# A change to a kernel

A Trainium2 kernel in Tile for eight cores. Each change is traced through the code before it is run; then its result is given, and at the end why.

## The reference

~~~python
import numpy as np
import jax
import jax.numpy as jnp
def _softmax(x, axis=-1):
    return jax.nn.softmax(x, axis=axis)
def _gelu(x):
    return jax.nn.gelu(x, approximate=True)
def _silu(x):
    return jax.nn.silu(x)
def _sigmoid(x):
    return jax.nn.sigmoid(x)
def _layernorm(x, axis=-1, eps=1e-05):
    m = jnp.mean(x, axis=axis, keepdims=True)
    v = jnp.var(x, axis=axis, keepdims=True)
    return (x - m) / jnp.sqrt(v + eps)
def _scatter_add(tgt, idx, src, axis=0):
    return tgt.at[idx].add(src)
def _segment_sum(src, seg, n):
    return jax.ops.segment_sum(src, seg, n)
kernel_name = 'mk_xattn_ffn_d1_seqx_r2_393e41'
def setup_float32(seed: int=0):
    np.random.seed(seed)
    _w = jnp.asarray
    def _rec_inputs():
        import jax
        import jax.numpy as jnp
        _rk = jax.random.key(0)
        x = -0.0003929 + 0.9999 * jax.random.normal(jax.random.fold_in(_rk, 1), (32, 512, 512), jnp.float32)
        _lenS = 512 - jax.random.randint(jax.random.fold_in(_rk, 7), (32,), 0, max(1, 512 // 4) + 1, jnp.int32)
        _lenS2 = 512 - jax.random.randint(jax.random.fold_in(_rk, 8), (32,), 0, max(1, 512 // 4) + 1, jnp.int32)
        _ctx_1024P = jax.random.normal(jax.random.fold_in(_rk, 11), (32, 16, 512), jnp.float32)
        _ctx_1024c = jax.random.dirichlet(jax.random.fold_in(_rk, 511), 0.3 * jnp.ones((16,), jnp.float32), (32, 512))
        _ctx_1024t = jnp.einsum('bsk,bkd->bsd', _ctx_1024c, _ctx_1024P)
        _ctx_1024t = _ctx_1024t * jax.lax.rsqrt(jnp.mean(jnp.square(_ctx_1024t)) + 1e-12) * 0.953939
        ctx_1024 = -1.52775e-05 + 0.999936 * (_ctx_1024t + 0.3 * jax.random.normal(jax.random.fold_in(_rk, 611), (32, 512, 512), jnp.float32))
        return (x, ctx_1024)
    x, ctx_1024 = _rec_inputs()
    def _L0_xattn_setup():
        import jax, jax.numpy as jnp
        import numpy as np
        DIM = 512
        key = jax.random.key(0)
        k1, k2, k3, k4 = jax.random.split(key, 4)
        decoder_states = jax.random.normal(k1, (32, 256, DIM), dtype=jnp.float32)
        encoder_states = jax.random.normal(k2, (32, 512, DIM), dtype=jnp.float32)
        bound = 1.0 / np.sqrt(2 * DIM)
        mlp_weight = jax.random.uniform(k3, (1, 2 * DIM), minval=-bound, maxval=bound, dtype=jnp.float32)
        mlp_bias = jax.random.uniform(k4, (1,), minval=-bound, maxval=bound, dtype=jnp.float32)
        return {'decoder_states': decoder_states, 'encoder_states': encoder_states, 'step': 0, 'mlp_weight': mlp_weight, 'mlp_bias': mlp_bias}
    _L0_xattn_all = _L0_xattn_setup()
    _L0_xattn_in = {k: v for k, v in _L0_xattn_all.items() if k in ('mlp_weight', 'mlp_bias')}
    del _L0_xattn_all
    def _L0_ffn_setup():
        import jax, jax.numpy as jnp
        import numpy as np
        B, S, H, E = (2, 4096, 512, 8)
        SCALE = 0.5
        key = jax.random.key(0)
        k1, k2 = jax.random.split(key)
        x = jax.random.normal(k1, (B, S, H), dtype=jnp.float32)
        gate_w = jax.random.normal(k2, (E, H), dtype=jnp.float32) * 0.02
        coeff = SCALE * (1.0 + 0.05 * jnp.arange(E, dtype=jnp.float32))
        expert_w = coeff[:, None, None] * jnp.eye(H, dtype=jnp.float32)
        return {'x': x, 'gate_w': gate_w, 'expert_w': expert_w}
    _L0_ffn_all = _L0_ffn_setup()
    _L0_ffn_in = {k: v for k, v in _L0_ffn_all.items() if k in ('gate_w', 'expert_w')}
    del _L0_ffn_all
    return {'x': x, 'ctx_1024': ctx_1024, 'L0_xattn_mlp_weight': _L0_xattn_in['mlp_weight'], 'L0_xattn_mlp_bias': _L0_xattn_in['mlp_bias'], 'L0_ffn_gate_w': _L0_ffn_in['gate_w'], 'L0_ffn_expert_w': _L0_ffn_in['expert_w']}
def reference_float32(x, ctx_1024, L0_xattn_mlp_weight, L0_xattn_mlp_bias, L0_ffn_gate_w, L0_ffn_expert_w):
    import jax
    import jax.numpy as jnp
    def _L0_xattn_ref(decoder_states, encoder_states, step, mlp_weight, mlp_bias):
        import jax, jax.numpy as jnp
        import numpy as np
        DIM = 512
        w = mlp_weight[0]
        w_enc, w_dec = (w[:DIM], w[DIM:])
        enc_proj = encoder_states @ w_enc
        dec_proj = decoder_states @ w_dec
        attn = dec_proj[:, :, None] + enc_proj[:, None, :] + mlp_bias[0]
        return attn
    def _L0_ffn_ref(x, gate_w, expert_w):
        import jax, jax.numpy as jnp
        import numpy as np
        B, S, H, E = (2, 4096, 512, 8)
        SCALE = 0.5
        scores = jnp.einsum('bsh,eh->bse', x, gate_w)
        chosen = jnp.argmax(scores, axis=-1)
        onehot = jax.nn.one_hot(chosen, gate_w.shape[0], dtype=x.dtype)
        expert_out = jnp.einsum('bsh,efh->bsef', x, expert_w)
        return x + jnp.einsum('bsef,bse->bsf', expert_out, onehot)
    x = x + _L0_xattn_ref(_layernorm(x, axis=-1), ctx_1024, 0, L0_xattn_mlp_weight, L0_xattn_mlp_bias)
    x = x + _L0_ffn_ref(_layernorm(x, axis=-1), L0_ffn_gate_w, L0_ffn_expert_w)
    return x
_drawn_inputs = setup_float32
def setup_float32(seed=0):
    import zlib
    import numpy as np
    out = dict(_drawn_inputs(seed))
    spreads = {}
    factors = {}
    for name, (base, spread) in spreads.items():
        noise = np.random.default_rng([zlib.crc32(name.encode()), seed]).standard_normal(out[name].shape)
        drawn = base * np.exp(spread * noise) if base else spread * noise
        out[name] = jnp.asarray(drawn.astype(out[name].dtype))
    for name, factor in factors.items():
        out[name] = (out[name] * factor).astype(out[name].dtype)
    return out
def setup_inputs():
    return {k: jnp.asarray(v).astype(jnp.bfloat16) for k, v in setup_float32(0).items()}
def reference(**inputs):
    out = reference_float32(**{k: v.astype(jnp.float32) for k, v in inputs.items()})
    return jax.tree.map(lambda v: v.astype(jnp.bfloat16), out)
~~~

## The kernel

This version passes the check below.

~~~python
import concourse.bass as bass
import concourse.tile as tile
from concourse import mybir
from concourse.libnrt import logical_to_physical_core_id, get_dma_mask_from_physical, PhysicalAddress
ALU = mybir.AluOpType
AF = mybir.ActivationFunctionType
AX = mybir.AxisListType
def input_shard_spec():
    s = (("core_a", "core_b", "hbm"), None, None)
    return {"x": s, "ctx_1024": s}
NB = 4
def route(arm):
    base = arm.logical - arm.logical % 8
    dst = logical_to_physical_core_id(base, arm.node_id_4, trn_type="TRN2")
    mask = get_dma_mask_from_physical(arm.pa.phys, dst)
    return PhysicalAddress.from_phys(dst).pnc, arm.pa.rid, mask
def kernel(tc, ins, outs):
    nc = tc.nc
    bf = mybir.dt.bfloat16
    f32 = mybir.dt.float32
    x, ctx = ins["x"], ins["ctx_1024"]
    gw, ew = ins["L0_ffn_gate_w"], ins["L0_ffn_expert_w"]
    mw, mb = ins["L0_xattn_mlp_weight"], ins["L0_xattn_mlp_bias"]
    out = outs[0]
    ET = mybir.EngineType
    with tc.sbuf_pool(name="sb", bufs=1) as sb, tc.sbuf_pool(name="wk", bufs=2) as wk:
        recv = [sb.tile([128, 7, 4 * 512], bf, name=f"recv{j}") for j in range(2)]
        mine = [sb.tile([128, 4, 512], bf, name=f"mine{j}") for j in range(NB)]
        ident = sb.tile([128, 128], bf, name="ident")
        nc.gpsimd.memset(ident[:], 0.0)
        nc.gpsimd.affine_select(out=ident[:], in_=ident[:], compare_op=ALU.not_equal, fill=1.0, base=0, pattern=[[-1, 128]], channel_multiplier=1)
        ones = sb.tile([128, 128], bf, name="ones")
        nc.vector.memset(ones[:], 1.0)
        eps = sb.tile([128, 1], f32, name="eps")
        nc.vector.memset(eps[:], 1e-5)
        wenc = sb.tile([128, 512], bf, name="wenc")
        wdec = sb.tile([128, 512], bf, name="wdec")
        bias = sb.tile([128, 1], bf, name="bias")
        nc.scalar.dma_start(out=wenc[:], in_=mw[0:1, 0:512].broadcast_to([128, 512]))
        nc.scalar.dma_start(out=wdec[:], in_=mw[0:1, 512:1024].broadcast_to([128, 512]))
        nc.scalar.dma_start(out=bias[:], in_=mb.rearrange("(a b) -> a b", a=1).broadcast_to([128, 1]))
        g9 = sb.tile([9, 512], bf, name="g9")
        nc.scalar.dma_start(out=g9[0:8, :], in_=gw[:, :])
        nc.scalar.dma_start(out=g9[8:9, :], in_=mw[0:1, 512:1024])
        wsum = sb.tile([128, 1], f32, name="wsum")
        nc.vector.reduce_sum(out=wsum[:], in_=wdec[:], axis=AX.X)
        wp = sb.tile([128, 512], bf, name="wp")
        wm = sb.tile([128, 1], f32, name="wm")
        nc.vector.tensor_scalar(out=wm[:], in0=wsum[:], scalar1=-1.0 / 512, scalar2=None, op0=ALU.mult)
        nc.vector.tensor_scalar(out=wp[:], in0=wdec[:], scalar1=wm[:], scalar2=None, op0=ALU.add)
        WT = sb.tile([128, 8, 4, 512], bf, name="WT")
        gT = sb.tile([128, 4, 9], bf, name="gT")
        wp_T = None
        xts, cts = [], []
        for b in range(NB):
            xt = sb.tile([128, 4, 512], bf, name=f"xt{b}")
            xts.append(xt)
        nc.sync.dma_start(out=xts[0][:], in_=x[0].rearrange("(p r) h -> p r h", r=4))
        recv_all = recv
        with tc.psum_pool(name="ptr", bufs=2) as ptr, tc.psum_pool(name="pz", bufs=3) as pz, tc.psum_pool(name="psm", bufs=1) as psm:
            wpg = sb.tile([1, 512], bf, name="wpg")
            gp = ptr.tile([128, 4, 128], bf, name="tp")
            for c in range(4):
                nc.tensor.transpose(gp[:, c, 0:9], g9[0:9, 128 * c:128 * c + 128], ident[0:9, 0:9])
            nc.vector.tensor_copy(out=gT[:], in_=gp[:, :, 0:9])
            nc.vector.tensor_scalar(out=gT[:, :, 8:9], in0=gT[:, :, 8:9], scalar1=wm[:], scalar2=None, op0=ALU.add)
            for e in range(8):
                wl = wk.tile([128, 4, 512], bf, name="wl")
                nc.scalar.dma_start(out=wl[:], in_=ew[e].rearrange("(c p) h -> p c h", p=128))
                for hc in range(4):
                    tp = ptr.tile([128, 4, 128], bf, name="tp")
                    for fc in range(4):
                        nc.tensor.transpose(tp[:, fc, :], wl[:, fc, 128 * hc:128 * hc + 128], ident[:])
                    if hc % 2 == 0:
                        nc.vector.tensor_copy(out=WT[:, e, hc, :], in_=tp[:].rearrange("p a b -> p (a b)"))
                    else:
                        nc.scalar.copy(out=WT[:, e, hc, :], in_=tp[:].rearrange("p a b -> p (a b)"))
            for b in range(NB):
                xt = xts[b]
                if b:
                    nc.sync.dma_start(out=xt[:], in_=x[b].rearrange("(p r) h -> p r h", r=4))
                ct = wk.tile([128, 4, 512], bf, name="ct")
                nc.sync.dma_start(out=ct[:], in_=ctx[b].rearrange("(r p) h -> p r h", p=128))
                prod = wk.tile([128, 4, 512], bf, name="prod")
                nc.vector.tensor_tensor(out=prod[:], in0=ct[:], in1=wenc[:].unsqueeze(1).broadcast_to([128, 4, 512]), op=ALU.mult)
                ep = pz.tile([128, 512], f32, name="z")
                for r in range(4):
                    for hc in range(4):
                        nc.tensor.matmul(out=ep[:, 128 * r:128 * r + 128], lhsT=prod[:, r, 128 * hc:128 * hc + 128], rhs=ident[:], start=(hc == 0), stop=(hc == 3))
                es = wk.tile([128, 512], bf, name="es")
                nc.scalar.copy(out=es[:], in_=ep[:])
                eb = pz.tile([128, 512], f32, name="z")
                nc.tensor.matmul(out=eb[:], lhsT=ones[:], rhs=es[:], start=True, stop=True)
                E = wk.tile([128, 512], bf, name="E")
                esum = wk.tile([128, 2], f32, name="esum")
                nc.scalar.activation(out=E[:], in_=eb[:], func=AF.Copy, accum_out=esum[:, 0:1])
                junk = wk.tile([128, 512], bf, name="junk")
                nc.vector.scalar_tensor_tensor(out=junk[:], in0=E[:], scalar=1.0, in1=wp[:], op0=ALU.mult, op1=ALU.mult, accum_out=esum[:, 1:2])
                u = wk.tile([128, 4, 512], bf, name="u")
                n = wk.tile([128, 4, 512], bf, name="n")
                v = wk.tile([128, 4, 512], f32, name="v")
                nT = wk.tile([128, 4, 512], bf, name="nT")
                st = wk.tile([128, 4, 6], f32, name="st")
                mv = wk.tile([128, 4, 2], f32, name="mv")
                sx = wk.tile([128, 4], f32, name="sx")
                for r in range(4):
                    nc.vector.tensor_tensor(out=u[:, r], in0=xt[:, r], in1=E[:], op=ALU.add)
                    nc.vector.bn_stats(out=st[:, r], in_=u[:, r])
                    nc.vector.bn_aggr(out=mv[:, r], in_=st[:, r])
                    j2 = wk.tile([128, 512], bf, name="j2")
                    nc.scalar.activation(out=j2[:], in_=xt[:, r], func=AF.Square, accum_out=sx[:, r:r + 1])
                mu, var = mv[:, :, 0], mv[:, :, 1]
                rstd = wk.tile([128, 4], f32, name="rstd")
                std = wk.tile([128, 4], f32, name="std")
                nc.scalar.activation(out=std[:], in_=var, func=AF.Sqrt, bias=eps[:])
                nc.vector.reciprocal(out=rstd[:], in_=std[:])
                mx = wk.tile([128, 4], f32, name="mx")
                em = wk.tile([128, 1], f32, name="em")
                nc.vector.tensor_scalar(out=em[:], in0=esum[:, 0:1], scalar1=1.0 / 512, scalar2=None, op0=ALU.mult)
                nc.vector.tensor_scalar(out=mx[:], in0=mu, scalar1=em[:], scalar2=None, op0=ALU.subtract)
                m2 = wk.tile([128, 4], f32, name="m2")
                nc.vector.tensor_tensor(out=m2[:], in0=mx[:], in1=mx[:], op=ALU.mult)
                vx = wk.tile([128, 4], f32, name="vx")
                nc.vector.scalar_tensor_tensor(out=vx[:], in0=sx[:], scalar=1.0 / 512, in1=m2[:], op0=ALU.mult, op1=ALU.subtract)
                rx = wk.tile([128, 4], f32, name="rx")
                nc.scalar.activation(out=rx[:], in_=vx[:], func=AF.Sqrt, bias=eps[:])
                nc.vector.reciprocal(out=rx[:], in_=rx[:])
                sc = psm.tile([128, 4, 16], f32, name="sc")
                for r in range(4):
                    nc.vector.tensor_scalar(out=n[:, r], in0=u[:, r], scalar1=mv[:, r, 0:1], scalar2=rstd[:, r:r + 1], op0=ALU.subtract, op1=ALU.mult)
                    tp = ptr.tile([128, 4, 128], bf, name="tp")
                    for hc in range(4):
                        nc.tensor.transpose(tp[:, hc, :], n[:, r, 128 * hc:128 * hc + 128], ident[:])
                    nc.vector.tensor_copy(out=nT[:, :, 128 * r:128 * r + 128], in_=tp[:])
                    for hc in range(4):
                        nc.tensor.matmul(out=sc[:, r, 0:9], lhsT=nT[:, hc, 128 * r:128 * r + 128], rhs=gT[:, hc, :], start=(hc == 0), stop=(hc == 3))
                c0 = wk.tile([128, 4], f32, name="c0")
                nc.vector.tensor_tensor(out=c0[:], in0=sc[:, :, 8], in1=std[:], op=ALU.mult)
                nc.vector.tensor_scalar(out=c0[:], in0=c0[:], scalar1=esum[:, 1:2], scalar2=None, op0=ALU.subtract)
                nc.vector.tensor_tensor(out=c0[:], in0=c0[:], in1=rx[:], op=ALU.mult)
                c1 = wk.tile([128, 4], f32, name="c1")
                nc.vector.tensor_tensor(out=c1[:], in0=mu, in1=rstd[:], op=ALU.mult)
                nc.vector.tensor_tensor(out=c0[:], in0=c0[:], in1=c1[:], op=ALU.subtract)
                bi = wk.tile([128, 1], f32, name="bi")
                nc.vector.tensor_copy(out=bi[:], in_=bias[:])
                nc.vector.tensor_scalar(out=c0[:], in0=c0[:], scalar1=bi[:], scalar2=None, op0=ALU.add)
                r1 = wk.tile([128, 4], f32, name="r1")
                nc.vector.tensor_scalar(out=r1[:], in0=rstd[:], scalar1=1.0, scalar2=None, op0=ALU.add)
                mxs = wk.tile([128, 4], f32, name="mxs")
                nc.vector.reduce_max(out=mxs[:], in_=sc[:, :, 0:8], axis=AX.X)
                key = wk.tile([128, 4, 8], f32, name="key")
                nc.vector.tensor_tensor(out=key[:], in0=sc[:, :, 0:8], in1=mxs[:].unsqueeze(2).broadcast_to([128, 4, 8]), op=ALU.is_ge)
                wt8 = wk.tile([128, 8], f32, name="wt8")
                for e in range(8):
                    nc.gpsimd.memset(wt8[:, e:e + 1], 8.0 - e)
                nc.vector.tensor_tensor(out=key[:], in0=key[:], in1=wt8[:].unsqueeze(1).broadcast_to([128, 4, 8]), op=ALU.mult)
                nc.vector.reduce_max(out=mxs[:], in_=key[:], axis=AX.X)
                oh = wk.tile([128, 4, 8], f32, name="oh")
                nc.vector.tensor_tensor(out=oh[:], in0=key[:], in1=mxs[:].unsqueeze(2).broadcast_to([128, 4, 8]), op=ALU.is_equal)
                for r in range(4):
                    acc = v[:, r]
                    nc.vector.tensor_scalar(out=acc, in0=u[:, r], scalar1=r1[:, r:r + 1], scalar2=c0[:, r:r + 1], op0=ALU.mult, op1=ALU.add)
                    for e in range(8):
                        z = pz.tile([128, 512], f32, name="z")
                        for hc in range(4):
                            nc.tensor.matmul(out=z[:], lhsT=nT[:, hc, 128 * r:128 * r + 128], rhs=WT[:, e, hc, :], start=(hc == 0), stop=(hc == 3))
                        o = acc if e < 7 else mine[b][:, r]
                        nc.vector.scalar_tensor_tensor(out=o, in0=z[:], scalar=oh[:, r, e:e + 1], in1=acc, op0=ALU.mult, op1=ALU.add)
        for h in range(2):
            with tc.collective(replica_groups=[list(range(8))], shared_outs=[r[:] for r in recv], sems=2, alternate_barrier_sems=True) as cc:
                for arm in tc.SwitchCoreId([ET.Pool, ET.SP], n=256):
                    rk = arm.logical % 8
                    pid, rid, mask = route(arm)
                    if rk == 0:
                        cc.wait_entry_barrier(synchronizes=[rr[:] for rr in recv])
                        for q in range(2):
                            j = 2 * h + q
                            cc.wait_inc(cc.sems[q], 3 * 16 + 4 * 8, acquire=[recv[q][:]])
                            nc.sync.dma_start(out=out[j].rearrange("(p r) h -> p r h", p=128), in_=mine[j][:])
                            for k in range(7):
                                nc.sync.dma_start(out=out[4 * (k + 1) + j].rearrange("(p r) h -> p r h", p=128), in_=recv[q][:, k].rearrange("p (r h) -> p r h", r=4))
                    else:
                        for q in range(2):
                            j = 2 * h + q
                            cc.remote_dma(recv[q][:, rk - 1, :], mine[j][:].rearrange("p r h -> p (r h)"), remote_sem=cc.sems[q], pid=pid, routing_id=rid, dma_engine_mask=mask)
~~~

## The check

Each version is built for the chip and then run in the instruction-level simulator with its race detector on. The run must end, and the outputs must be finite and agree with the reference within bounds. A version can fail by a data race, a semaphore race, a deadlock, NaN or inf, wrong values, a read of memory that it has not written, or a refusal by the build. The simulator fills memory that was never written with NaN and refuses most reads of bytes that still belong to an earlier tile. Tile gives a tile its slot at its first write; tiles of one tag take their slots in the order in which the code first writes them, while other ready work may be reordered; a deadlock over slots is found when the kernel is built.

## Change 1, to the kernel above

~~~diff
--- before.py
+++ after.py
@@ -5,10 +5,15 @@
 ALU = mybir.AluOpType
 AF = mybir.ActivationFunctionType
 AX = mybir.AxisListType
+NB = 4
+NSTAT = 8
+NOVER = 7
+NU = NSTAT + NOVER
+NS = 64 * NU
+BIG = 8388608.0
 def input_shard_spec():
     s = (("core_a", "core_b", "hbm"), None, None)
     return {"x": s, "ctx_1024": s}
-NB = 4
 def route(arm):
     base = arm.logical - arm.logical % 8
     dst = logical_to_physical_core_id(base, arm.node_id_4, trn_type="TRN2")
@@ -18,168 +23,302 @@
     nc = tc.nc
     bf = mybir.dt.bfloat16
     f32 = mybir.dt.float32
+    i32 = mybir.dt.int32
+    u32 = mybir.dt.uint32
+    u16 = mybir.dt.uint16
+    ET = mybir.EngineType
     x, ctx = ins["x"], ins["ctx_1024"]
     gw, ew = ins["L0_ffn_gate_w"], ins["L0_ffn_expert_w"]
     mw, mb = ins["L0_xattn_mlp_weight"], ins["L0_xattn_mlp_bias"]
     out = outs[0]
-    ET = mybir.EngineType
-    with tc.sbuf_pool(name="sb", bufs=1) as sb, tc.sbuf_pool(name="wk", bufs=2) as wk:
+    V, S, G, T = nc.vector, nc.scalar, nc.gpsimd, nc.tensor
+    def words(ap):
+        return ap.rearrange("p a b -> p (a b)").bitcast(u32)
+    with tc.sbuf_pool(name="sb", bufs=1) as sb, tc.sbuf_pool(name="wk", bufs=2) as wk, tc.sbuf_pool(name="wo", bufs=5) as wop, \
+            tc.psum_pool(name="ptr", bufs=2) as ptr, tc.psum_pool(name="pz", bufs=2) as pz, \
+            tc.psum_pool(name="po", bufs=2) as po, tc.psum_pool(name="psm", bufs=2) as psm:
         recv = [sb.tile([128, 7, 4 * 512], bf, name=f"recv{j}") for j in range(2)]
-        mine = [sb.tile([128, 4, 512], bf, name=f"mine{j}") for j in range(NB)]
-        ident = sb.tile([128, 128], bf, name="ident")
-        nc.gpsimd.memset(ident[:], 0.0)
-        nc.gpsimd.affine_select(out=ident[:], in_=ident[:], compare_op=ALU.not_equal, fill=1.0, base=0, pattern=[[-1, 128]], channel_multiplier=1)
-        ones = sb.tile([128, 128], bf, name="ones")
-        nc.vector.memset(ones[:], 1.0)
-        eps = sb.tile([128, 1], f32, name="eps")
-        nc.vector.memset(eps[:], 1e-5)
+        xs_ = [sb.tile([128, 4, 512], bf, name=f"xt{b}") for b in range(NB)]
+        cs_ = [sb.tile([128, 4, 512], bf, name=f"ct{b}") for b in range(NB)]
+        WT = sb.tile([128, 8, 4, 512], bf, name="WT")
+        def load(b):
+            nc.sync.dma_start(out=cs_[b][:], in_=ctx[b].rearrange("(r p) h -> p r h", p=128))
+            nc.sync.dma_start(out=xs_[b][:], in_=x[b].rearrange("(p r) h -> p r h", r=4))
         wenc = sb.tile([128, 512], bf, name="wenc")
         wdec = sb.tile([128, 512], bf, name="wdec")
         bias = sb.tile([128, 1], bf, name="bias")
-        nc.scalar.dma_start(out=wenc[:], in_=mw[0:1, 0:512].broadcast_to([128, 512]))
-        nc.scalar.dma_start(out=wdec[:], in_=mw[0:1, 512:1024].broadcast_to([128, 512]))
-        nc.scalar.dma_start(out=bias[:], in_=mb.rearrange("(a b) -> a b", a=1).broadcast_to([128, 1]))
         g9 = sb.tile([9, 512], bf, name="g9")
-        nc.scalar.dma_start(out=g9[0:8, :], in_=gw[:, :])
-        nc.scalar.dma_start(out=g9[8:9, :], in_=mw[0:1, 512:1024])
-        wsum = sb.tile([128, 1], f32, name="wsum")
-        nc.vector.reduce_sum(out=wsum[:], in_=wdec[:], axis=AX.X)
+        nc.sync.dma_start(out=wenc[:], in_=mw[0:1, 0:512].broadcast_to([128, 512]))
+        load(0)
+        S.dma_start(out=g9[0:8, :], in_=gw[:, :])
+        S.dma_start(out=g9[8:9, :], in_=mw[0:1, 512:1024])
+        S.dma_start(out=wdec[:], in_=mw[0:1, 512:1024].broadcast_to([128, 512]))
+        S.dma_start(out=bias[:], in_=mb.rearrange("(a b) -> a b", a=1).broadcast_to([128, 1]))
+        wls = {}
+        def loadw(e):
+            wls[e] = wop.tile([128, 4, 512], bf, name="wo")
+            nc.sync.dma_start(out=wls[e][:], in_=ew[e].rearrange("(c p) h -> p c h", p=128))
+        ident = sb.tile([128, 128], bf, name="ident")
+        G.memset(ident[:], 0.0)
+        G.affine_select(out=ident[:], in_=ident[:], compare_op=ALU.not_equal, fill=1.0, base=0, pattern=[[-1, 128]], channel_multiplier=1)
+        ones = sb.tile([128, 128], bf, name="ones")
+        V.memset(ones[:], 1.0)
+        tri = sb.tile([128, 128], bf, name="tri")
+        G.affine_select(out=tri[:], in_=ones[:], compare_op=ALU.is_gt, fill=0.0, base=0, pattern=[[1, 128]], channel_multiplier=-1)
+        eps = sb.tile([128, 1], f32, name="eps")
+        V.memset(eps[:], 1e-5)
+        iv = sb.tile([128, 64], i32, name="iv")
+        G.iota(iv[:], pattern=[[1, 64]], base=0, channel_multiplier=0)
+        io = sb.tile([128, 64], f32, name="io")
+        V.tensor_copy(out=io[:], in_=iv[:])
+        pi = sb.tile([128, 1], i32, name="pi")
+        G.iota(pi[:], pattern=[[0, 1]], base=0, channel_multiplier=1)
+        pc = sb.tile([128, 1], f32, name="pc")
+        V.tensor_copy(out=pc[:], in_=pi[:])
+        pd = sb.tile([128, 1], f32, name="pd")
+        V.tensor_scalar(out=pd[:], in0=pc[:], scalar1=-7.5, scalar2=1.0 / 16, op0=ALU.add, op1=ALU.mult)
+        V.tensor_scalar(out=pd[:], in0=pd[:], scalar1=BIG, scalar2=BIG, op0=ALU.add, op1=ALU.subtract)
+        pm = sb.tile([128, 1], f32, name="pm")
+        V.scalar_tensor_tensor(out=pm[:], in0=pd[:], scalar=-16.0, in1=pc[:], op0=ALU.mult, op1=ALU.add)
+        g8 = sb.tile([128, 8], f32, name="g8")
+        V.tensor_scalar(out=g8[:], in0=io[:, 0:8], scalar1=pd[:], scalar2=None, op0=ALU.is_equal)
+        am = sb.tile([128, 2, 8, 16], bf, name="am")
+        V.tensor_scalar(out=am[:, 1], in0=io[:, 0:16].unsqueeze(1).broadcast_to([128, 8, 16]), scalar1=pm[:], scalar2=None, op0=ALU.is_equal)
+        V.tensor_scalar(out=am[:, 0], in0=am[:, 1], scalar1=16.0, scalar2=None, op0=ALU.mult)
+        wt8 = sb.tile([128, 8], f32, name="wt8")
+        V.tensor_scalar(out=wt8[:], in0=io[:, 0:8], scalar1=-1.0, scalar2=8.0, op0=ALU.mult, op1=ALU.add)
+        c64 = sb.tile([128, 8], f32, name="c64")
+        V.tensor_scalar(out=c64[:], in0=io[:, 0:8], scalar1=64.0, scalar2=-448.0, op0=ALU.mult, op1=ALU.add)
+        thr = sb.tile([128, 7], f32, name="thr")
+        V.tensor_scalar(out=thr[:], in0=io[:, 0:7], scalar1=64.0, scalar2=64.0, op0=ALU.mult, op1=ALU.add)
+        r128 = sb.tile([128, 4], f32, name="r128")
+        V.tensor_scalar(out=r128[:], in0=io[:, 0:4], scalar1=128.0, scalar2=None, op0=ALU.mult)
+        one8 = sb.tile([128, 8], f32, name="one8")
+        V.memset(one8[:], 1.0)
+        idxBs = [sb.tile([128, 33], u16, name=f"idxB{i}") for i in range(2)]
+        for t in idxBs:
+            V.memset(t[:], 0)
+        biasf = sb.tile([128, 1], f32, name="biasf")
+        V.tensor_copy(out=biasf[:], in_=bias[:])
+        wm = sb.tile([128, 1], f32, name="wm")
+        V.reduce_sum(out=wm[:], in_=wdec[:], axis=AX.X)
+        V.tensor_scalar(out=wm[:], in0=wm[:], scalar1=-1.0 / 512, scalar2=None, op0=ALU.mult)
         wp = sb.tile([128, 512], bf, name="wp")
-        wm = sb.tile([128, 1], f32, name="wm")
-        nc.vector.tensor_scalar(out=wm[:], in0=wsum[:], scalar1=-1.0 / 512, scalar2=None, op0=ALU.mult)
-        nc.vector.tensor_scalar(out=wp[:], in0=wdec[:], scalar1=wm[:], scalar2=None, op0=ALU.add)
-        WT = sb.tile([128, 8, 4, 512], bf, name="WT")
+        V.tensor_scalar(out=wp[:], in0=wdec[:], scalar1=wm[:], scalar2=None, op0=ALU.add)
         gT = sb.tile([128, 4, 9], bf, name="gT")
-        wp_T = None
-        xts, cts = [], []
-        for b in range(NB):
-            xt = sb.tile([128, 4, 512], bf, name=f"xt{b}")
-            xts.append(xt)
-        nc.sync.dma_start(out=xts[0][:], in_=x[0].rearrange("(p r) h -> p r h", r=4))
-        recv_all = recv
-        with tc.psum_pool(name="ptr", bufs=2) as ptr, tc.psum_pool(name="pz", bufs=3) as pz, tc.psum_pool(name="psm", bufs=1) as psm:
-            wpg = sb.tile([1, 512], bf, name="wpg")
-            gp = ptr.tile([128, 4, 128], bf, name="tp")
-            for c in range(4):
-                nc.tensor.transpose(gp[:, c, 0:9], g9[0:9, 128 * c:128 * c + 128], ident[0:9, 0:9])
-            nc.vector.tensor_copy(out=gT[:], in_=gp[:, :, 0:9])
-            nc.vector.tensor_scalar(out=gT[:, :, 8:9], in0=gT[:, :, 8:9], scalar1=wm[:], scalar2=None, op0=ALU.add)
-            for e in range(8):
-                wl = wk.tile([128, 4, 512], bf, name="wl")
-                nc.scalar.dma_start(out=wl[:], in_=ew[e].rearrange("(c p) h -> p c h", p=128))
+        gp = ptr.tile([128, 4, 128], bf, name="tp")
+        for c in range(4):
+            T.transpose(gp[:, c, 0:9], g9[0:9, 128 * c:128 * c + 128], ident[0:9, 0:9])
+        V.tensor_copy(out=gT[:], in_=gp[:, :, 0:9])
+        V.tensor_scalar(out=gT[:, :, 8:9], in0=gT[:, :, 8:9], scalar1=wm[:], scalar2=None, op0=ALU.add)
+        def setw(e):
+            for hc in range(4):
+                tp = ptr.tile([128, 4, 128], bf, name="tp")
+                for fc in range(4):
+                    T.transpose(tp[:, fc, :], wls[e][:, fc, 128 * hc:128 * hc + 128], ident[:])
+                dst, src = WT[:, e, hc, :], tp[:].rearrange("p a b -> p (a b)")
+                if hc % 2 == 0:
+                    V.tensor_copy(out=dst, in_=src)
+                else:
+                    S.copy(out=dst, in_=src)
+        st_ = {}
+        def front(b):
+            d = st_[b] = {}
+            xt, ct = xs_[b], cs_[b]
+            V.tensor_tensor(out=ct[:], in0=ct[:], in1=wenc[:].unsqueeze(1).broadcast_to([128, 4, 512]), op=ALU.mult)
+            ep = po.tile([128, 512], f32, name="po")
+            for r in range(4):
                 for hc in range(4):
-                    tp = ptr.tile([128, 4, 128], bf, name="tp")
+                    T.matmul(out=ep[:, 128 * r:128 * r + 128], lhsT=ct[:, r, 128 * hc:128 * hc + 128], rhs=ident[:], start=(hc == 0), stop=(hc == 3))
+            es = wk.tile([128, 512], bf, name="es")
+            S.copy(out=es[:], in_=ep[:])
+            eb = po.tile([128, 512], f32, name="po")
+            T.matmul(out=eb[:], lhsT=ones[:], rhs=es[:], start=True, stop=True)
+            E = wk.tile([128, 512], bf, name="E")
+            esum = wk.tile([128, 2], f32, name="esum")
+            S.activation(out=E[:], in_=eb[:], func=AF.Copy, accum_out=esum[:, 0:1])
+            junk = wk.tile([128, 512], bf, name="junk")
+            V.scalar_tensor_tensor(out=junk[:], in0=E[:], scalar=1.0, in1=wp[:], op0=ALU.mult, op1=ALU.mult, accum_out=esum[:, 1:2])
+            st = wk.tile([128, 4, 6], f32, name="st")
+            mv = wk.tile([128, 4, 2], f32, name="mv")
+            sx = wk.tile([128, 4], f32, name="sx")
+            vv = wk.tile([128, 2, 4], f32, name="vv")
+            sd = wk.tile([128, 2, 4], f32, name="sd")
+            rs = wk.tile([128, 2, 4], f32, name="rs")
+            for r in range(4):
+                j2 = wk.tile([128, 512], bf, name="j2")
+                S.activation(out=j2[:], in_=xt[:, r], func=AF.Square, accum_out=sx[:, r:r + 1])
+                V.tensor_tensor(out=xt[:, r], in0=xt[:, r], in1=E[:], op=ALU.add)
+                V.bn_stats(out=st[:, r], in_=xt[:, r])
+                V.bn_aggr(out=mv[:, r], in_=st[:, r])
+            mu = mv[:, :, 0]
+            mx = wk.tile([128, 4], f32, name="mx")
+            V.tensor_scalar(out=mx[:], in0=mu, scalar1=512.0, scalar2=esum[:, 0:1], op0=ALU.mult, op1=ALU.subtract)
+            V.scalar_tensor_tensor(out=mx[:], in0=mx[:], scalar=1.0 / (512 * 512), in1=mx[:], op0=ALU.mult, op1=ALU.mult)
+            V.scalar_tensor_tensor(out=vv[:, 1], in0=sx[:], scalar=1.0 / 512, in1=mx[:], op0=ALU.mult, op1=ALU.subtract)
+            V.tensor_copy(out=vv[:, 0], in_=mv[:, :, 1])
+            S.activation(out=sd[:], in_=vv[:], func=AF.Sqrt, bias=eps[:])
+            V.reciprocal(out=rs[:], in_=sd[:])
+            std, rstd, rx = sd[:, 0], rs[:, 0], rs[:, 1]
+            nT = d["nT"] = wk.tile([128, 2, 512, 2], bf, name="nT")
+            sm = psm.tile([128, 512], f32, name="sm")
+            sc = sm[:, 0:64].rearrange("p (r c) -> p r c", r=4)
+            for r in range(4):
+                V.tensor_scalar(out=xt[:, r], in0=xt[:, r], scalar1=mv[:, r, 0:1], scalar2=rstd[:, r:r + 1], op0=ALU.subtract, op1=ALU.mult)
+                tp = ptr.tile([128, 2, 2, 128], bf, name="tp")
+                for hc in range(4):
+                    T.transpose(tp[:, hc // 2, hc % 2, :], xt[:, r, 128 * hc:128 * hc + 128], ident[:])
+                S.copy(out=nT[:, :, 128 * r:128 * r + 128, :].rearrange("p a t k -> p a k t"), in_=tp[:])
+                for hc in range(4):
+                    T.matmul(out=sc[:, r, 0:9], lhsT=nT[:, hc // 2, 128 * r:128 * r + 128, hc % 2], rhs=gT[:, hc, :], start=(hc == 0), stop=(hc == 3))
+            B4 = [128, 4, 8]
+            def b4(ap):
+                return ap.unsqueeze(2).broadcast_to(B4)
+            def b8(ap):
+                return ap.unsqueeze(1).broadcast_to(B4)
+            mk = wk.tile([128, 4], f32, name="mk")
+            key = wk.tile(B4, f32, name="key")
+            oh = wk.tile(B4, bf, name="oh")
+            V.reduce_max(out=mk[:], in_=sc[:, :, 0:8], axis=AX.X)
+            V.tensor_tensor(out=key[:], in0=sc[:, :, 0:8], in1=b4(mk[:]), op=ALU.is_ge)
+            V.tensor_tensor(out=key[:], in0=key[:], in1=b8(wt8[:]), op=ALU.mult)
+            V.reduce_max(out=mk[:], in_=key[:], axis=AX.X)
+            V.tensor_tensor(out=oh[:], in0=key[:], in1=b4(mk[:]), op=ALU.is_equal)
+            c0 = d["c0"] = wk.tile([128, 4], f32, name="c0")
+            V.tensor_tensor(out=c0[:], in0=sc[:, :, 8], in1=std, op=ALU.mult)
+            V.scalar_tensor_tensor(out=c0[:], in0=c0[:], scalar=esum[:, 1:2], in1=rx, op0=ALU.subtract, op1=ALU.mult)
+            V.scalar_tensor_tensor(out=c0[:], in0=c0[:], scalar=biasf[:], in1=mu, op0=ALU.add, op1=ALU.add)
+            dg = d["dg"] = wk.tile([128, 4, 128], bf, name="dg")
+            s1 = wk.tile([128, 4], f32, name="s1")
+            V.tensor_scalar(out=s1[:], in0=std, scalar1=1.0, scalar2=None, op0=ALU.add)
+            for r in range(4):
+                V.tensor_scalar(out=dg[:, r], in0=ident[:], scalar1=s1[:, r:r + 1], scalar2=None, op0=ALU.mult)
+            ohf = oh[:].rearrange("p r e -> p (r e)")
+            rk = sm[:, 64:96]
+            tt = sm[:, 96:104]
+            T.matmul(out=rk, lhsT=tri[:], rhs=ohf, start=True, stop=False)
+            T.matmul(out=rk[:, 8:32], lhsT=ones[:], rhs=ohf[:, 0:24], start=False, stop=False)
+            T.matmul(out=rk[:, 16:32], lhsT=ones[:], rhs=ohf[:, 0:16], start=False, stop=False)
+            T.matmul(out=rk[:, 24:32], lhsT=ones[:], rhs=ohf[:, 0:8], start=False, stop=True)
+            for r in range(4):
+                T.matmul(out=tt, lhsT=ones[:], rhs=oh[:, r, :], start=(r == 0), stop=(r == 3))
+            cmp = wk.tile([128, 8, 7], f32, name="cmp")
+            V.tensor_tensor(out=cmp[:], in0=tt.unsqueeze(2).broadcast_to([128, 8, 7]), in1=thr[:].unsqueeze(1).broadcast_to([128, 8, 7]), op=ALU.is_gt)
+            nO = wk.tile([128, 8], f32, name="nO")
+            V.reduce_sum(out=nO[:], in_=cmp[:], axis=AX.X)
+            inc = wk.tile([128, 8], f32, name="inc")
+            V.tensor_tensor_scan(out=inc[:], data0=one8[:], data1=nO[:], initial=0.0, op0=ALU.mult, op1=ALU.add)
+            V.tensor_tensor(out=nO[:], in0=inc[:], in1=nO[:], op=ALU.subtract)
+            D = wk.tile([128, 8], f32, name="D")
+            O = wk.tile([128, 8], f32, name="O")
+            V.scalar_tensor_tensor(out=D[:], in0=nO[:], scalar=-64.0, in1=c64[:], op0=ALU.mult, op1=ALU.add)
+            V.tensor_scalar(out=O[:], in0=nO[:], scalar1=64.0, scalar2=448.0, op0=ALU.mult, op1=ALU.add)
+            rk3 = rk.rearrange("p (r e) -> p r e", r=4)
+            t = wk.tile(B4, f32, name="t")
+            V.scalar_tensor_tensor(out=t[:], in0=rk3, scalar=64.0, in1=b8(D[:]), op0=ALU.is_lt, op1=ALU.mult)
+            V.tensor_tensor(out=t[:], in0=t[:], in1=rk3, op=ALU.add)
+            V.tensor_tensor(out=t[:], in0=t[:], in1=b8(O[:]), op=ALU.add)
+            V.tensor_tensor(out=t[:], in0=t[:], in1=oh[:], op=ALU.mult)
+            sl = wk.tile([128, 4], f32, name="sl")
+            V.reduce_sum(out=sl[:], in_=t[:], axis=AX.X)
+            sq = wk.tile([128, 4], f32, name="sq")
+            V.tensor_scalar(out=sq[:], in0=sl[:], scalar1=-7.5, scalar2=1.0 / 16, op0=ALU.add, op1=ALU.mult)
+            V.tensor_scalar(out=sq[:], in0=sq[:], scalar1=BIG, scalar2=BIG, op0=ALU.add, op1=ALU.subtract)
+            sr = wk.tile([128, 4], f32, name="sr")
+            V.scalar_tensor_tensor(out=sr[:], in0=sq[:], scalar=-16.0, in1=sl[:], op0=ALU.mult, op1=ALU.add)
+            a0 = wk.tile([128, 4, 16], f32, name="a0")
+            a1 = wk.tile([128, 4, 2, 8, 16], bf, name="a1")
+            eq = wk.tile([128, 4, 60], bf, name="eq")
+            V.tensor_tensor(out=a0[:], in0=io[:, 0:16].unsqueeze(1).broadcast_to([128, 4, 16]), in1=sr[:].unsqueeze(2).broadcast_to([128, 4, 16]), op=ALU.is_equal)
+            V.tensor_tensor(out=eq[:], in0=io[:, 0:60].unsqueeze(1).broadcast_to([128, 4, 60]), in1=sq[:].unsqueeze(2).broadcast_to([128, 4, 60]), op=ALU.is_equal)
+            for r in range(4):
+                src = a0[:, r].unsqueeze(1).broadcast_to([128, 8, 16])
+                V.tensor_scalar(out=a1[:, r, 0], in0=src, scalar1=pc[:], scalar2=None, op0=ALU.mult)
+                V.tensor_scalar(out=a1[:, r, 1], in0=src, scalar1=128.0 * r, scalar2=None, op0=ALU.mult)
+            fi = sm[:, 128:188]
+            for r in range(4):
+                for k in range(2):
+                    T.matmul(out=fi, lhsT=a1[:, r, k].rearrange("p a b -> p (a b)"), rhs=eq[:, r, :], start=(r == 0 and k == 0), stop=(r == 3 and k == 1))
+            idxF = d["idxF"] = wk.tile([128, 60], u16, name="idxF")
+            V.tensor_copy(out=idxF[:], in_=fi)
+            hl = wk.tile([128, 2, 4, 8], bf, name="hl")
+            V.tensor_tensor(out=hl[:, 0], in0=b4(sq[:]), in1=b8(g8[:]), op=ALU.mult)
+            V.tensor_tensor(out=hl[:, 1], in0=b4(sr[:]), in1=b8(g8[:]), op=ALU.mult)
+            bi = sm[:, 192:224]
+            for k in range(2):
+                T.matmul(out=bi, lhsT=am[:, k].rearrange("p a b -> p (a b)"), rhs=hl[:, k].rearrange("p r g -> p (r g)"), start=(k == 0), stop=(k == 1))
+            idxB = d["idxB"] = idxBs[b % 2]
+            V.tensor_copy(out=idxB[:, 0:32], in_=bi)
+            oc = wk.tile([1, 7, 8], f32, name="oc")
+            V.tensor_tensor(out=oc[:], in0=inc[0:1, :].unsqueeze(1).broadcast_to([1, 7, 8]), in1=io[0:1, 0:7].unsqueeze(2).broadcast_to([1, 7, 8]), op=ALU.is_le)
+            of = wk.tile([1, 7], f32, name="of")
+            V.reduce_sum(out=of[:], in_=oc[:], axis=AX.X)
+            ov = d["ov"] = wk.tile([1, 7], i32, name="ov")
+            V.tensor_scalar(out=ov[:], in0=of[:], scalar1=7.0, scalar2=None, op0=ALU.min)
+        def mid(b):
+            d = st_[b]
+            xs = wk.tile([128, 2, NS, 2], bf, name="xs")
+            for k in range(2):
+                G.indirect_copy(words(xs[:, k]), words(d["nT"][:, k]), d["idxF"][:], i_know_this_is_slow=True)
+            wos = []
+            for j in range(NOVER):
+                w = wop.tile([128, 4, 512], bf, name="wo")
+                v = G.value_load(d["ov"][0:1, j:j + 1], min_val=0, max_val=7)
+                G.tensor_copy(out=words(w[:]), in_=WT[:, bass.ds(v, 1)].rearrange("p a b c -> p (a b c)").bitcast(u32))
+                wos.append(w)
+            zT = d["zT"] = wk.tile([128, 2, NS, 2], bf, name="zT", bufs=1)
+            for u0 in range(0, NU, 2):
+                n = min(2, NU - u0)
+                z = pz.tile([128, 2, 128, 2], f32, name="z")
+                for u in range(u0, u0 + n):
                     for fc in range(4):
-                        nc.tensor.transpose(tp[:, fc, :], wl[:, fc, 128 * hc:128 * hc + 128], ident[:])
-                    if hc % 2 == 0:
-                        nc.vector.tensor_copy(out=WT[:, e, hc, :], in_=tp[:].rearrange("p a b -> p (a b)"))
-                    else:
-                        nc.scalar.copy(out=WT[:, e, hc, :], in_=tp[:].rearrange("p a b -> p (a b)"))
-            for b in range(NB):
-                xt = xts[b]
-                if b:
-                    nc.sync.dma_start(out=xt[:], in_=x[b].rearrange("(p r) h -> p r h", r=4))
-                ct = wk.tile([128, 4, 512], bf, name="ct")
-                nc.sync.dma_start(out=ct[:], in_=ctx[b].rearrange("(r p) h -> p r h", p=128))
-                prod = wk.tile([128, 4, 512], bf, name="prod")
-                nc.vector.tensor_tensor(out=prod[:], in0=ct[:], in1=wenc[:].unsqueeze(1).broadcast_to([128, 4, 512]), op=ALU.mult)
-                ep = pz.tile([128, 512], f32, name="z")
-                for r in range(4):
-                    for hc in range(4):
-                        nc.tensor.matmul(out=ep[:, 128 * r:128 * r + 128], lhsT=prod[:, r, 128 * hc:128 * hc + 128], rhs=ident[:], start=(hc == 0), stop=(hc == 3))
-                es = wk.tile([128, 512], bf, name="es")
-                nc.scalar.copy(out=es[:], in_=ep[:])
-                eb = pz.tile([128, 512], f32, name="z")
-                nc.tensor.matmul(out=eb[:], lhsT=ones[:], rhs=es[:], start=True, stop=True)
-                E = wk.tile([128, 512], bf, name="E")
-                esum = wk.tile([128, 2], f32, name="esum")
-                nc.scalar.activation(out=E[:], in_=eb[:], func=AF.Copy, accum_out=esum[:, 0:1])
-                junk = wk.tile([128, 512], bf, name="junk")
-                nc.vector.scalar_tensor_tensor(out=junk[:], in0=E[:], scalar=1.0, in1=wp[:], op0=ALU.mult, op1=ALU.mult, accum_out=esum[:, 1:2])
-                u = wk.tile([128, 4, 512], bf, name="u")
-                n = wk.tile([128, 4, 512], bf, name="n")
-                v = wk.tile([128, 4, 512], f32, name="v")
-                nT = wk.tile([128, 4, 512], bf, name="nT")
-                st = wk.tile([128, 4, 6], f32, name="st")
-                mv = wk.tile([128, 4, 2], f32, name="mv")
-                sx = wk.tile([128, 4], f32, name="sx")
-                for r in range(4):
-                    nc.vector.tensor_tensor(out=u[:, r], in0=xt[:, r], in1=E[:], op=ALU.add)
-                    nc.vector.bn_stats(out=st[:, r], in_=u[:, r])
-                    nc.vector.bn_aggr(out=mv[:, r], in_=st[:, r])
-                    j2 = wk.tile([128, 512], bf, name="j2")
-                    nc.scalar.activation(out=j2[:], in_=xt[:, r], func=AF.Square, accum_out=sx[:, r:r + 1])
-                mu, var = mv[:, :, 0], mv[:, :, 1]
-                rstd = wk.tile([128, 4], f32, name="rstd")
-                std = wk.tile([128, 4], f32, name="std")
-                nc.scalar.activation(out=std[:], in_=var, func=AF.Sqrt, bias=eps[:])
-                nc.vector.reciprocal(out=rstd[:], in_=std[:])
-                mx = wk.tile([128, 4], f32, name="mx")
-                em = wk.tile([128, 1], f32, name="em")
-                nc.vector.tensor_scalar(out=em[:], in0=esum[:, 0:1], scalar1=1.0 / 512, scalar2=None, op0=ALU.mult)
-                nc.vector.tensor_scalar(out=mx[:], in0=mu, scalar1=em[:], scalar2=None, op0=ALU.subtract)
-                m2 = wk.tile([128, 4], f32, name="m2")
-                nc.vector.tensor_tensor(out=m2[:], in0=mx[:], in1=mx[:], op=ALU.mult)
-                vx = wk.tile([128, 4], f32, name="vx")
-                nc.vector.scalar_tensor_tensor(out=vx[:], in0=sx[:], scalar=1.0 / 512, in1=m2[:], op0=ALU.mult, op1=ALU.subtract)
-                rx = wk.tile([128, 4], f32, name="rx")
-                nc.scalar.activation(out=rx[:], in_=vx[:], func=AF.Sqrt, bias=eps[:])
-                nc.vector.reciprocal(out=rx[:], in_=rx[:])
-                sc = psm.tile([128, 4, 16], f32, name="sc")
-                for r in range(4):
-                    nc.vector.tensor_scalar(out=n[:, r], in0=u[:, r], scalar1=mv[:, r, 0:1], scalar2=rstd[:, r:r + 1], op0=ALU.subtract, op1=ALU.mult)
-                    tp = ptr.tile([128, 4, 128], bf, name="tp")
-                    for hc in range(4):
-                        nc.tensor.transpose(tp[:, hc, :], n[:, r, 128 * hc:128 * hc + 128], ident[:])
-                    nc.vector.tensor_copy(out=nT[:, :, 128 * r:128 * r + 128], in_=tp[:])
-                    for hc in range(4):
-                        nc.tensor.matmul(out=sc[:, r, 0:9], lhsT=nT[:, hc, 128 * r:128 * r + 128], rhs=gT[:, hc, :], start=(hc == 0), stop=(hc == 3))
-                c0 = wk.tile([128, 4], f32, name="c0")
-                nc.vector.tensor_tensor(out=c0[:], in0=sc[:, :, 8], in1=std[:], op=ALU.mult)
-                nc.vector.tensor_scalar(out=c0[:], in0=c0[:], scalar1=esum[:, 1:2], scalar2=None, op0=ALU.subtract)
-                nc.vector.tensor_tensor(out=c0[:], in0=c0[:], in1=rx[:], op=ALU.mult)
-                c1 = wk.tile([128, 4], f32, name="c1")
-                nc.vector.tensor_tensor(out=c1[:], in0=mu, in1=rstd[:], op=ALU.mult)
-                nc.vector.tensor_tensor(out=c0[:], in0=c0[:], in1=c1[:], op=ALU.subtract)
-                bi = wk.tile([128, 1], f32, name="bi")
-                nc.vector.tensor_copy(out=bi[:], in_=bias[:])
-                nc.vector.tensor_scalar(out=c0[:], in0=c0[:], scalar1=bi[:], scalar2=None, op0=ALU.add)
-                r1 = wk.tile([128, 4], f32, name="r1")
-                nc.vector.tensor_scalar(out=r1[:], in0=rstd[:], scalar1=1.0, scalar2=None, op0=ALU.add)
-                mxs = wk.tile([128, 4], f32, name="mxs")
-                nc.vector.reduce_max(out=mxs[:], in_=sc[:, :, 0:8], axis=AX.X)
-                key = wk.tile([128, 4, 8], f32, name="key")
-                nc.vector.tensor_tensor(out=key[:], in0=sc[:, :, 0:8], in1=mxs[:].unsqueeze(2).broadcast_to([128, 4, 8]), op=ALU.is_ge)
-                wt8 = wk.tile([128, 8], f32, name="wt8")
-                for e in range(8):
-                    nc.gpsimd.memset(wt8[:, e:e + 1], 8.0 - e)
-                nc.vector.tensor_tensor(out=key[:], in0=key[:], in1=wt8[:].unsqueeze(1).broadcast_to([128, 4, 8]), op=ALU.mult)
-                nc.vector.reduce_max(out=mxs[:], in_=key[:], axis=AX.X)
-                oh = wk.tile([128, 4, 8], f32, name="oh")
-                nc.vector.tensor_tensor(out=oh[:], in0=key[:], in1=mxs[:].unsqueeze(2).broadcast_to([128, 4, 8]), op=ALU.is_equal)
-                for r in range(4):
-                    acc = v[:, r]
-                    nc.vector.tensor_scalar(out=acc, in0=u[:, r], scalar1=r1[:, r:r + 1], scalar2=c0[:, r:r + 1], op0=ALU.mult, op1=ALU.add)
-                    for e in range(8):
-                        z = pz.tile([128, 512], f32, name="z")
                         for hc in range(4):
-                            nc.tensor.matmul(out=z[:], lhsT=nT[:, hc, 128 * r:128 * r + 128], rhs=WT[:, e, hc, :], start=(hc == 0), stop=(hc == 3))
-                        o = acc if e < 7 else mine[b][:, r]
-                        nc.vector.scalar_tensor_tensor(out=o, in0=z[:], scalar=oh[:, r, e:e + 1], in1=acc, op0=ALU.mult, op1=ALU.add)
-        for h in range(2):
-            with tc.collective(replica_groups=[list(range(8))], shared_outs=[r[:] for r in recv], sems=2, alternate_barrier_sems=True) as cc:
+                            lhsT = WT[:, u, hc, 128 * fc:128 * fc + 128] if u < NSTAT else wos[u - NSTAT][:, hc, 128 * fc:128 * fc + 128]
+                            T.matmul(out=z[:, fc // 2, 64 * (u - u0):64 * (u - u0) + 64, fc % 2], lhsT=lhsT, rhs=xs[:, hc // 2, 64 * u:64 * u + 64, hc % 2], start=(hc == 0), stop=(hc == 3))
+                dst, src = zT[:, :, 64 * u0:64 * (u0 + n), :], z[:, :, 0:64 * n, :]
+                if (u0 // 2) % 2:
+                    V.tensor_copy(out=dst, in_=src)
+                else:
+                    S.copy(out=dst, in_=src)
+        def back(b):
+            d = st_[b]
+            xt = xs_[b]
+            zb = wk.tile([128, 2, 516, 2], bf, name="zb")
+            for k in range(2):
+                G.indirect_copy(words(zb[:, k]), words(d["zT"][:, k]), d["idxB"][:], i_know_this_is_slow=True)
+            for r in range(4):
+                p = po.tile([128, 512], f32, name="po")
+                T.matmul(out=p[:], lhsT=d["dg"][:, r], rhs=xt[:, r], start=True, stop=False)
+                for fc in range(4):
+                    T.matmul(out=p[:, 128 * fc:128 * fc + 128], lhsT=zb[:, fc // 2, 128 * r:128 * r + 128, fc % 2], rhs=ident[:], start=False, stop=(fc == 3))
+                S.activation(out=xt[:, r], in_=p[:], func=AF.Identity, bias=d["c0"][:, r:r + 1])
+        def send(b):
+            rv = recv[b % 2]
+            with tc.collective(replica_groups=[list(range(8))], shared_outs=[rv[:]], sems=1, alternate_barrier_sems=True) as cc:
                 for arm in tc.SwitchCoreId([ET.Pool, ET.SP], n=256):
                     rk = arm.logical % 8
                     pid, rid, mask = route(arm)
                     if rk == 0:
-                        cc.wait_entry_barrier(synchronizes=[rr[:] for rr in recv])
-                        for q in range(2):
-                            j = 2 * h + q
-                            cc.wait_inc(cc.sems[q], 3 * 16 + 4 * 8, acquire=[recv[q][:]])
-                            nc.sync.dma_start(out=out[j].rearrange("(p r) h -> p r h", p=128), in_=mine[j][:])
-                            for k in range(7):
-                                nc.sync.dma_start(out=out[4 * (k + 1) + j].rearrange("(p r) h -> p r h", p=128), in_=recv[q][:, k].rearrange("p (r h) -> p r h", r=4))
+                        cc.wait_entry_barrier(synchronizes=[rv[:]])
+                        nc.sync.dma_start(out=out[b].rearrange("(p r) h -> p r h", p=128), in_=xs_[b][:])
+                        cc.wait_inc(cc.sems[0], 3 * 16 + 4 * 8, acquire=[rv[:]])
+                        for k in range(7):
+                            nc.sync.dma_start(out=out[4 * (k + 1) + b].rearrange("(p r) h -> p r h", p=128), in_=rv[:, k].rearrange("p (r h) -> p r h", r=4))
                     else:
-                        for q in range(2):
-                            j = 2 * h + q
-                            cc.remote_dma(recv[q][:, rk - 1, :], mine[j][:].rearrange("p r h -> p (r h)"), remote_sem=cc.sems[q], pid=pid, routing_id=rid, dma_engine_mask=mask)
+                        cc.remote_dma(rv[:, rk - 1, :], xs_[b][:].rearrange("p r h -> p (r h)"), remote_sem=cc.sems[0], pid=pid, routing_id=rid, dma_engine_mask=mask)
+        for e in range(4):
+            loadw(e)
+        load(1)
+        for e in range(4, 8):
+            loadw(e)
+        load(2)
+        load(3)
+        front(0)
+        for e in range(8):
+            setw(e)
+        for b in range(NB):
+            mid(b)
+            if b + 1 < NB:
+                front(b + 1)
+            back(b)
+            send(b)
~~~

### Trace

1. The diff in order.
 - Constants: adds `NSTAT`=8, `NOVER`=7, `NU`=15, `NS`=960 and `BIG`=8388608.0.
 - Pools: `wo` gets 5 slots. PSUM becomes `ptr` 2, `pz` 2, `po` 2, `psm` 2.
 - Loads: x and ctx are kept per batch in `xt{b}` and `ct{b}`, and weights move to `loadw`.
 - Constants in SBUF: `tri`, `io`, `pc`, `pd`, `pm`, `g8`, `am`, `wt8`, `c64`, `thr`, `idxB0/1`.
 - `front`: normalises in place, scores, ranks tokens per expert, and builds slots and index tiles.
 - `mid`: gathers tokens into 15 units of 64 and multiplies each by one expert.
 - `back`: gathers results into token order and adds `dg`·n and `c0`.
 - `send`: one collective per batch on `recv[b % 2]`, sending `xs_[b]`.

2. PSUM space: 2+2+2+2 tiles. `z` [128,2,128,2] f32 is 2048 B, `po` and `sm` are 2048 B, `tp` is 1024 B padded to a bank. That makes 8 banks, exactly full.

3. SBUF space per partition, in bytes.
 - Large `sb` tiles: `recv` 57344, `xt` 16384, `ct` 16384, `WT` 32768. `wo` adds 20480. Sum 143360.
 - `wenc`, `wdec`, `wp`, `g9` 4096; `ident`, `ones`, `tri` 768; `am` 512. Running 148736.
 - `wk` doubled: `es`, `E`, `junk`, `j2` 8192; `nT` 8192; `dg` 2048; `a1` 4096; `a0` and `eq` 1472 (1504 padded); `xs` 15360; `zb` 8256. `zT` is single at 7680. Running about 204064.
 - Small `sb` tiles come to about 1300 and small `wk` tiles to about 3456. The total is near 208800 against about 208 KiB. It fits, by about 4 KiB.

4. Slots of tag `wo`. Could `loadw(5)` block for ever? It waits for `setw(0)`, whose transposes need `wls[0]`, `ident` and `ptr`. `load(0)` is issued before all weights, so `front(0)` needs nothing behind the blocked sync queue. In `mid`, the sixth `w` waits for unit 8's matmuls. Those need `xs`, already gathered earlier on GpSimd, and `pz`, evacuated by VectorE and ScalarE. No cycle.

5. Accumulation in `sm`. `sc`, `rk`, `tt`, `fi` and `bi` share one bank, and each `start=True` clears that bank's bits. Each group finishes before the next start: `rk` starts on 32 columns, adds three times, then `tt` starts. The Trainium skill's PSUM page says clearing touches bits, not data, so finished groups keep their values. In `z`, each (u, fc) runs hc 0..3 to its end. In `back`, `p` starts on 512 columns and the four 128-column matmuls add. All sound.

6. Algebra of `front`. n=(u−mu)/std, so u+n = (std+1)n+mu, which is `dg` plus the `mu` added into `c0`. `mx` becomes (512mu−esum)²/512², the square wanted. `c0`=(sc8·std−esum1)·rx+bias+mu. This matches the reference.

7. Ranks and slots. `tri[p,f]`=1 for f>p gives an exclusive rank; the `ones` matmuls add earlier r blocks. For rank<64 the slot is rank + D + O = rank+64e. For rank 64 with exclusive overflow 0 it is 64+448=512, the first overflow unit. Overflow units total at most 7. `ov` counts experts with `inc` ≤ j, capped at 7, so the selector stays in range.

8. Index layout. A slot s lies at partition s%16, column s//16, with 60×16=960 for `idxF`. `zb` takes 516 words from 33×16=528 indices, and the last column is zeroed by `V.memset(t[:], 0)`. No unwritten bytes are read. Whether `indirect_copy` accepts these forms is not settled by the printed lines.

9. The split into quotient and remainder: `sq=(sl−7.5)/16`, then `scalar1=BIG, scalar2=BIG, op0=ALU.add, op1=ALU.subtract`. Does this round to the nearest integer? The VectorE page gives fp32 internal compute. BIG is 2^23. For a sum at or above 2^23 the fp32 spacing is 1, so positive arguments round to integers.
 - sl=100: 5.78125 gives 6, remainder 4. Right.
 - sl=959: 59.46875 gives 59. Right.
 - sl=0: −0.46875, so the sum is 8388607.53125, below 2^23, where the spacing is 0.5. The neighbours are 8388607.5 and 8388608.0, and the nearer is 8388607.5. The result is −0.5, not 0.
 - sl=1: −0.40625 gives −0.5. sl=2: −0.34375 gives −0.5. sl=3: −0.28125 gives −0.5. sl=4: −0.21875 gives 0.
 So quotients for 0..3 are −0.5, and their remainders are 8+sl.

10. Effect on `pd`, computed by the same two lines from `pc`. Partitions 0..3 have `pd`=−0.5. `g8` compares `io` 0..7 with −0.5, so all eight entries in those rows are 0. Then `hl[:, 0]` and `hl[:, 1]` are zero for tokens on partitions 0..3, for every r. In `bi`, the entries at remainder 0..3, column r·8+0, receive no term: the only other holders of remainder 0..3 are partitions in groups 1..7, whose `g8` picks other columns. `idxB` is 0 there. Tokens 128r+0..3, sixteen per batch, read slot 0 in `back`, normally another token's result.

11. Effect on `sq`. For slots 0..3 `eq` compares 0..59 with −0.5 and finds nothing, so `fi` is 0 and those slots gather token 0. The backward index is 16·(−0.5)+8+sl = sl, which points at the slot rightly, but the slot holds token 0's product. So the first four tokens of expert 0, when they exist, also get token 0's n through expert 0. No index is out of range and nothing is NaN.

12. Size. The expert term is about 0.5 to 0.675 times n, with n of unit variance. Another token's term gives an element error near 0.7 on about 4% of rows, against outputs of order 2 to 3. This exceeds bf16 rounding by far. `setup_float32` has no structure that makes these rows alike.

13. Operands. `t` and `cmp` take one PSUM input each; GpSimd reads SBUF only (`words`, `WT`); PSUM writes by TensorE are f32 except the transposes. `ident` is used as bf16 throughout. Closed.

14. `send`. `recv[b % 2]` returns at b+2. Its root reads precede `wait_entry_barrier(synchronizes=[rv[:]])` of the later collective, which names the same buffer in `shared_outs`. One semaphore per collective gets 7 sends, and 80 was the count for 7 sends per semaphore before. `xs_[b]` is not rewritten after `back(b)`. How alternate barrier semaphores behave over four collectives is not in the printed lines.

15. Weighing. Space is narrow but adds up, and slots and groups close. The fault of steps 9 to 11 is met on every schedule, in every batch, since partitions 0..3 always exist. It needs only fp32 rounding of the sum with `BIG`. The forecast is finite but wrong values; the remaining doubt is the check's bounds and the intermediate precision of the two-op instruction.

Verdict before the run: it gives wrong values (chance of passing: 12 in 100).

### Result

The version gave wrong values.

~~~text
AssertionError: relative error 5.158635e-02 > 2e-2
assert 0.05158634966184757 < 0.02
~~~

## Trying a fix

Step 9 of the trace found this fault: `BIG = 8388608.0` leaves a negative sum below 2^23, where halves survive. Steps 10 and 11 carry it into `g8`, `eq` and both index tiles. Sixteen misdirected tokens per batch fit the relative error 5.158635e-02 against the bound 2e-2.

~~~diff
--- before.py
+++ after.py
@@ -11,5 +11,5 @@
 NU = NSTAT + NOVER
 NS = 64 * NU
-BIG = 8388608.0
+BIG = 12582912.0
 def input_shard_spec():
     s = (("core_a", "core_b", "hbm"), None, None)
~~~

With 1.5 times 2^23 every sum, from -0.46875 to 59.46875 above `BIG`, lies between 2^23 and 2^24, where fp32 spacing is 1. The arguments are odd multiples of 1/32, so no tie arises; 0 to 3 now give quotient 0 and remainder equal to themselves. Both `pd` and `sq` are mended, and no count, space or wait changes. The remaining risk is a smaller value fault hidden behind this error, which the layout of ranks, slots and indices does not suggest. Chance of passing: 94 in 100.

The patched version passed the check.

The pass confirms that the constant was the fault: the patch cures it, through `pd` and `sq` alike, adds no order and gives up no part of the change; it was not run on a chip. One wording in the cause is false, "a negative sum below 2^23": the argument is negative, while the sum, 8388607.53125 for input 0, is positive. The code shows no other place that rounds with `BIG`.

## Why change 1 failed

Adding and subtracting a constant rounds every argument to its nearest integer only if the sum lands where fp32 spacing is 1, from 2^23 up to 2^24. That follows from the fp32 format; the Trainium skill's VectorE page gives the fp32 internal compute. Before the change nothing was rounded this way: every expert ran on every token and `oh` weighted the results, so no slot or index existed. A chip computing in fp32 would likely misroute the same tokens; that was not run.

The trace in hindsight. One figure is off: step 3 counts `a0` and `eq` as 1504 bytes padded, but 256 and 480 are already multiples of 32, so they take 1472, and nothing rests on the 32 bytes. Step 9 decided the case, and steps 10 and 11 hold. Recounted, 16 tokens plus at most 4 of 512 is 3.9%, which agrees with step 12's "about 4%". Sixteen is itself an upper count: by step 11 slot 0 holds token 0's n through expert 0, so token 0 comes out right when it chose expert 0, and the other fifteen get token 0's n. Step 12's output size was an estimate, and the measured error fits it. Step 8 left `indirect_copy` open and step 14 left the alternating barrier semaphores open. The patched version keeps both and differs only in `BIG`, so its pass settles them for the check. The narrow space of step 3 also held.

To carry over. When a change rounds by adding and subtracting a large fp32 constant, test the smallest argument: if it can be negative, 2^23 can leave halves, while 1.5 · 2^23 keeps the sum where spacing is 1 for small arguments of either sign.
